# A change to a kernel

A Trainium2 kernel in Tile for eight cores. Each change is traced through the code before it is run; then its result is given, and at the end why.

## The inputs

From the reference program:

~~~python
kernel_name = 'mk_adaln_d1_jaxref_r4_f00bca'
~~~

The reference program's inputs, by name, type and shape, before any split over the cores:

~~~text
L0_attn_x: bfloat16 [4, 1024, 256]
L0_attn_rms_scale: bfloat16 [256]
L0_attn_split_scale: bfloat16 [256]
L0_attn_W_K: bfloat16 [256, 512]
L0_attn_W_ugg: bfloat16 [256, 1536]
L0_attn_W_out: bfloat16 [512, 256]
L0_ffn_Wg: bfloat16 [256, 8]
L0_ffn_bg: bfloat16 [8]
L0_ffn_W1: bfloat16 [8, 256, 1024]
L0_ffn_b1: bfloat16 [8, 1024]
L0_ffn_W2: bfloat16 [8, 1024, 256]
L0_ffn_b2: bfloat16 [8, 256]
L0_c: bfloat16 [4, 256]
L0_wmod: bfloat16 [256, 1536]
~~~

## The kernel

This version passes the check below.

~~~python
import concourse.bass as bass
import concourse.tile as tile
from concourse import mybir
from concourse.libnrt import (
    PhysicalAddress,
    get_dma_mask_from_physical,
    logical_to_physical_core_id,
)
from concourse.masks import make_identity
AF = mybir.ActivationFunctionType
ALU = mybir.AluOpType
BF = mybir.dt.bfloat16
F32 = mybir.dt.float32
U32 = mybir.dt.uint32
ET = mybir.EngineType
P = 128
T = 4
D = 256
NE = 8
GROUPS = [(0, 2), (2, 1), (3, 1)]
def input_shard_spec():
    return {
        "L0_attn_x": (("core_a", "core_b"), "hbm", None),
        "L0_c": (("core_a", "core_b"), None),
    }
def _route(arm, src_rank, dst_rank):
    base = arm.logical - arm.logical % 8
    s = logical_to_physical_core_id(base + src_rank, arm.node_id_4)
    d = logical_to_physical_core_id(base + dst_rank, arm.node_id_4)
    pa = PhysicalAddress.from_phys(d)
    return pa.pnc, pa.rid, get_dma_mask_from_physical(s, d)
def kernel(tc: tile.TileContext, ins: dict, outs: list) -> None:
    nc = tc.nc
    out = outs[0]
    chip = [list(range(8))]
    with (
        tc.tile_pool(name="sb", bufs=1) as sb,
        tc.tile_pool(name="wk", bufs=3) as wk,
        tc.tile_pool(name="ps", bufs=8, space=bass.MemoryType.PSUM) as psp,
    ):
        def bank(shape, dt=F32):
            return psp.tile(shape, dt, name="bank", tag="bank")
        cin = sb.tile([P, 4], F32, name="cin")
        allr = sb.tile([P, 8, T, D], BF, name="allr")
        nc.gpsimd.memset(cin[:], 0.0)
        cB = sb.tile([P, D], BF, name="cB")
        nc.scalar.dma_start(out=cB[:], in_=ins["L0_c"][0:1, :].to_broadcast([P, D]))
        x = sb.tile([P, T, D], BF, name="x")
        xv = ins["L0_attn_x"][0].rearrange("(t p) d -> p t d", p=P)
        nc.sync.dma_start(out=x[:, 0:2], in_=xv[:, 0:2])
        nc.sync.dma_start(out=x[:, 2:4], in_=xv[:, 2:4])
        wmod = sb.tile([P, 2, 6 * D], BF, name="wmod")
        wmv = ins["L0_wmod"][:, :].rearrange("(k p) n -> p k n", p=P)
        nc.scalar.dma_start(out=wmod[:, :, 0:512], in_=wmv[:, :, 0:512])
        stg = sb.tile([72, P], BF, name="stg")
        nc.gpsimd.memset(stg[:], 0.0)
        nc.gpsimd.dma_start(out=stg[0:64, :], in_=ins["L0_ffn_b1"][:, :].rearrange("e (j p) -> (e j) p", p=P))
        nc.gpsimd.dma_start(out=stg[64:66, :], in_=ins["L0_attn_rms_scale"][:].rearrange("(k p) -> k p", p=P))
        nc.gpsimd.dma_start(out=stg[66:68, :], in_=ins["L0_attn_split_scale"][:].rearrange("(k p) -> k p", p=P))
        watt = sb.tile([P, 2, 2048], BF, name="watt")
        nc.sync.dma_start(out=watt[:, :, 0:512], in_=ins["L0_attn_W_K"][:, :].rearrange("(k p) n -> p k n", p=P))
        nc.sync.dma_start(out=watt[:, :, 512:2048], in_=ins["L0_attn_W_ugg"][:, :].rearrange("(k p) n -> p k n", p=P))
        nc.sync.dma_start(out=wmod[:, :, 512:1536], in_=wmv[:, :, 512:1536])
        wout = sb.tile([P, 4, D], BF, name="wout")
        nc.sync.dma_start(out=wout[:], in_=ins["L0_attn_W_out"][:, :].rearrange("(k p) n -> p k n", p=P))
        wg = sb.tile([P, 2, NE], BF, name="wg")
        nc.gpsimd.dma_start(out=wg[:], in_=ins["L0_ffn_Wg"][:, :].rearrange("(k p) n -> p k n", p=P))
        bgB = sb.tile([P, NE], BF, name="bgB")
        nc.gpsimd.dma_start(out=bgB[:], in_=ins["L0_ffn_bg"][:].unsqueeze(0).to_broadcast([P, NE]))
        b2 = sb.tile([NE, D], BF, name="b2")
        nc.gpsimd.dma_start(out=b2[:], in_=ins["L0_ffn_b2"][:, :])
        w1 = [sb.tile([P, 2, 1024], BF, name=f"w1_{e}") for e in range(NE)]
        w2 = [sb.tile([P, 8, D], BF, name=f"w2_{e}") for e in range(NE)]
        for e in range(NE):
            nc.sync.dma_start(out=w1[e][:], in_=ins["L0_ffn_W1"][e].rearrange("(k p) f -> p k f", p=P))
            nc.sync.dma_start(out=w2[e][:], in_=ins["L0_ffn_W2"][e].rearrange("(k p) f -> p k f", p=P))
        ident = sb.tile([P, P], BF, name="ident")
        make_identity(nc, ident[:])
        mhalf = sb.tile([P, 4], F32, name="mhalf")
        nc.vector.memset(mhalf[:], -0.5)
        phalf = sb.tile([P, 4], F32, name="phalf")
        nc.vector.memset(phalf[:], 0.5)
        iota8 = sb.tile([P, NE], F32, name="iota8")
        for e in range(NE):
            nc.vector.memset(iota8[:, e : e + 1], float(e))
        Kt = [sb.tile([P, 513], F32, name=f"Kt{j}") for j in range(4)]
        for j in range(4):
            nc.gpsimd.memset(Kt[j][:, 0:1], 1.0)
        sg = sb.tile([P, D], BF, name="sg")
        nc.scalar.activation(sg[:], cB[:], AF.Sigmoid)
        sc = sb.tile([P, D], BF, name="sc")
        nc.vector.tensor_tensor(sc[:], cB[:], sg[:], op=ALU.mult)
        pt = bank([P, 2, P], BF)
        for k in range(2):
            nc.tensor.transpose(pt[:, k], sc[:, k * P : (k + 1) * P], ident[:])
        scT = sb.tile([P, 2, P], BF, name="scT")
        nc.vector.tensor_copy(scT[:], pt[:])
        def modrow(g):
            m = bank([P, 512])
            for k in range(2):
                nc.tensor.matmul(m[:], lhsT=scT[:, k], rhs=wmod[:, k, g * 512 : (g + 1) * 512], start=k == 0, stop=k == 1)
            return m
        saB = sb.tile([P, D], BF, name="saB")
        caB = sb.tile([P, D], BF, name="caB")
        m0 = modrow(0)
        nc.vector.tensor_copy(saB[:], m0[:, 0:D])
        nc.vector.tensor_scalar_add(caB[:], m0[:, D : 2 * D], 1.0)
        ptc = bank([P, 72], BF)
        nc.tensor.transpose(ptc[:], stg[:], ident[0:72, 0:72])
        cols = sb.tile([P, 72], F32, name="cols")
        nc.vector.tensor_copy(cols[:], ptc[:])
        ccol = sb.tile([P, 2], F32, name="ccol")
        nc.vector.tensor_tensor(ccol[:], cols[:, 64:66], cols[:, 66:68], op=ALU.mult)
        h = sb.tile([P, T, D], BF, name="h")
        xnT = sb.tile([P, 2, 512], BF, name="xnT")
        ptx = [bank([P, 512], BF) for _ in range(2)]
        def ln_stats(src_tiles, n):
            mv = wk.tile([P, n, 2], F32, name="mv")
            for i, s in enumerate(src_tiles):
                st = wk.tile([P, 6], F32, name="st")
                nc.vector.bn_stats(st[:], s)
                nc.vector.bn_aggr(mv[:, i], st[:])
            ve = wk.tile([P, n], F32, name="ve")
            nc.vector.tensor_scalar_add(ve[:], mv[:, :, 1], 1e-5)
            rs = wk.tile([P, n], F32, name="rs")
            nc.gpsimd.tensor_tensor(rs[:], ve[:], mhalf[:, 0:n], op=ALU.pow)
            return mv, rs
        for hp in range(2):
            ts = [2 * hp, 2 * hp + 1]
            mv, rs = ln_stats([x[:, t] for t in ts], 2)
            ss = wk.tile([P, 2], F32, name="ss")
            for i, t in enumerate(ts):
                xa = wk.tile([P, D], F32, name="xa")
                nc.vector.scalar_tensor_tensor(xa[:], x[:, t], mv[:, i, 0:1], caB[:], op0=ALU.subtract, op1=ALU.mult)
                nc.vector.scalar_tensor_tensor(h[:, t], xa[:], rs[:, i : i + 1], saB[:], op0=ALU.mult, op1=ALU.add)
                junk = wk.tile([P, D], BF, name="junk")
                nc.scalar.activation(junk[:], h[:, t], AF.Square, scale=1.0 / 16.0, accum_out=ss[:, i : i + 1])
            nrm = wk.tile([P, 2], F32, name="nrm")
            nc.gpsimd.tensor_tensor(nrm[:], ss[:], phalf[:, 0:2], op=ALU.pow)
            ne = wk.tile([P, 2], F32, name="ne")
            nc.vector.tensor_scalar_add(ne[:], nrm[:], 1e-8)
            rn = wk.tile([P, 2], F32, name="rn")
            nc.vector.reciprocal(rn[:], ne[:])
            for i, t in enumerate(ts):
                xn = wk.tile([P, D], BF, name="xn")
                nc.vector.tensor_scalar_mul(xn[:], h[:, t], rn[:, i : i + 1])
                for k in range(2):
                    nc.tensor.transpose(ptx[k][:, t * P : (t + 1) * P], xn[:, k * P : (k + 1) * P], ident[:])
        nc.vector.tensor_scalar_mul(xnT[:, 0], ptx[0][:], ccol[:, 0:1])
        nc.scalar.activation(xnT[:, 1], ptx[1][:], AF.Copy, scale=ccol[:, 1:2])
        o = [sb.tile([P, 512], BF, name=f"o{j}") for j in range(4)]
        ogs = [sb.tile([P, 512], BF, name=f"og{j}") for j in range(4)]
        us = [sb.tile([P, 512], BF, name=f"u{j}") for j in range(4)]
        gos = [sb.tile([P, 512], BF, name=f"go{j}") for j in range(4)]
        carry = sb.tile([P, 4], F32, name="carry")
        def proj(col):
            m = bank([P, 512])
            for k in range(2):
                nc.tensor.matmul(m[:], lhsT=watt[:, k, col : col + P], rhs=xnT[:, k], start=k == 0, stop=k == 1)
            return m
        for j in range(4):
            pk = proj(j * P)
            nc.scalar.activation(Kt[j][:, 1:513], pk[:], AF.Sigmoid)
            omk = wk.tile([P, 512], BF, name="omk")
            nc.scalar.activation(omk[:], pk[:], AF.Sigmoid, scale=-1.0)
            pg = proj(1024 + j * P)
            sgi = wk.tile([P, 512], BF, name="sgi")
            nc.scalar.activation(sgi[:], pg[:], AF.Sigmoid)
            pu = proj(512 + j * P)
            g2 = wk.tile([P, 512], BF, name="g2")
            nc.vector.tensor_tensor(g2[:], omk[:], sgi[:], op=ALU.mult)
            nc.vector.tensor_tensor(us[j][:], pu[:], g2[:], op=ALU.mult)
        for j in range(4):
            po = proj(1536 + j * P)
            nc.scalar.activation(gos[j][:], po[:], AF.Sigmoid)
        def clamp(dst, src):
            s1 = wk.tile([P, D], F32, name="s1")
            nc.vector.tensor_scalar(s1[:], src, 0.0, 0.5, op0=ALU.is_ge, op1=ALU.subtract)
            a1 = wk.tile([P, D], F32, name="a1")
            nc.scalar.activation(a1[:], src, AF.Abs, scale=2.0)
            nc.vector.scalar_tensor_tensor(dst, a1[:], 0.5, s1[:], op0=ALU.max, op1=ALU.mult)
        gaB = sb.tile([P, D], F32, name="gaB")
        gbB = sb.tile([P, D], F32, name="gbB")
        sbB = sb.tile([P, D], BF, name="sbB")
        cbB = sb.tile([P, D], BF, name="cbB")
        m1 = modrow(1)
        clamp(gaB[:], m1[:, 0:D])
        nc.vector.tensor_copy(sbB[:], m1[:, D : 2 * D])
        m2 = modrow(2)
        nc.vector.tensor_scalar_add(cbB[:], m2[:, 0:D], 1.0)
        clamp(gbB[:], m2[:, D : 2 * D])
        woutg = sb.tile([P, 4, D], BF, name="woutg")
        for j in range(4):
            nc.gpsimd.tensor_tensor(woutg[:, j], wout[:, j], gaB[:], op=ALU.mult)
        x2 = sb.tile([P, T, D], F32, name="x2")
        for t in range(T):
            nc.gpsimd.tensor_tensor(x2[:, t], h[:, t], gaB[:], op=ALU.mult)
            nc.gpsimd.tensor_tensor(x2[:, t], x2[:, t], x[:, t], op=ALU.add)
        with tc.collective(replica_groups=chip, shared_outs=[cin[:], allr[:]], sems=1 + len(GROUPS)) as cc:
            for arm in tc.SwitchCoreId([ET.Pool]):
                if arm.logical % 2 == 1:
                    _, _, m = _route(arm, arm.logical % 8 - 1, arm.logical % 8)
                    cc.wait_inc(cc.sems[0], bin(m).count("1"), acquire=[cin[:]])
            for j in range(4):
                nc.vector.tensor_tensor_scan(o[j][:], Kt[j][:, 0:512], us[j][:], cin[:, j : j + 1], op0=ALU.mult, op1=ALU.add)
                nc.vector.tensor_tensor(carry[:, j : j + 1], Kt[j][:, 512:513], o[j][:, 511:512], op=ALU.mult)
                nc.vector.tensor_tensor(ogs[j][:], o[j][:], gos[j][:], op=ALU.mult)
            for arm in tc.SwitchCoreId([ET.Pool]):
                r = arm.logical % 8
                if r % 2 == 0:
                    pid, rid, m = _route(arm, r, r + 1)
                    cc.remote_dma(cin[:], carry[:], remote_sem=cc.sems[0], pid=pid, routing_id=rid, dma_engine_mask=m)
            h2T = sb.tile([P, 2, 512], BF, name="h2T")
            acc = [sb.tile([P, D], F32, name=f"acc{t}") for t in range(T)]
            cw = [sb.tile([P, NE], F32, name=f"cw{t}") for t in range(T)]
            for t in range(T):
                py = bank([P, D])
                for j in range(4):
                    nc.tensor.matmul(py[:], lhsT=ogs[j][:, t * P : (t + 1) * P], rhs=woutg[:, j], start=j == 0, stop=j == 3)
                nc.vector.tensor_tensor(x2[:, t], x2[:, t], py[:], op=ALU.add)
                mv, rs = ln_stats([x2[:, t]], 1)
                xa = wk.tile([P, D], F32, name="xa")
                nc.vector.scalar_tensor_tensor(xa[:], x2[:, t], mv[:, 0, 0:1], cbB[:], op0=ALU.subtract, op1=ALU.mult)
                h2 = wk.tile([P, D], BF, name="h2")
                nc.vector.scalar_tensor_tensor(h2[:], xa[:], rs[:, 0:1], sbB[:], op0=ALU.mult, op1=ALU.add)
                pth = bank([P, 2, P], BF)
                for k in range(2):
                    nc.tensor.transpose(pth[:, k], h2[:, k * P : (k + 1) * P], ident[:])
                nc.scalar.activation(h2T[:, :, t * P : (t + 1) * P], pth[:], AF.Copy)
            for t in range(T):
                pl = bank([P, NE])
                for k in range(2):
                    nc.tensor.matmul(pl[:], lhsT=h2T[:, k, t * P : (t + 1) * P], rhs=wg[:, k], start=k == 0, stop=k == 1)
                lg = wk.tile([P, NE], F32, name="lg")
                nc.vector.tensor_tensor(lg[:], pl[:], bgB[:], op=ALU.add)
                v8 = wk.tile([P, 8], F32, name="v8")
                i8 = wk.tile([P, 8], U32, name="i8")
                nc.vector.max_with_indices(v8[:], i8[:], lg[:])
                f8 = wk.tile([P, 2], F32, name="f8")
                nc.vector.tensor_copy(f8[:], i8[:, 0:2])
                dl = wk.tile([P, 8], F32, name="dl")
                nc.vector.tensor_scalar(dl[:], v8[:], v8[:, 0:1], None, op0=ALU.subtract)
                sp = wk.tile([P, 8], F32, name="sp")
                sn = wk.tile([P, 8], F32, name="sn")
                nc.scalar.activation(sp[:], dl[:], AF.Sigmoid)
                nc.scalar.activation(sn[:], dl[:], AF.Sigmoid, scale=-1.0)
                rsn = wk.tile([P, 8], F32, name="rsn")
                nc.vector.reciprocal(rsn[:], sn[:])
                ex = wk.tile([P, 8], F32, name="ex")
                nc.vector.tensor_tensor(ex[:], sp[:], rsn[:], op=ALU.mult)
                z = wk.tile([P, 1], F32, name="z")
                nc.vector.reduce_sum(z[:], ex[:], axis=mybir.AxisListType.X)
                s2 = wk.tile([P, 1], F32, name="s2")
                nc.vector.tensor_tensor(s2[:], ex[:, 0:1], ex[:, 1:2], op=ALU.add)
                dn = wk.tile([P, 1], F32, name="dn")
                nc.vector.scalar_tensor_tensor(dn[:], z[:], 1e-8, s2[:], op0=ALU.mult, op1=ALU.add)
                rd = wk.tile([P, 1], F32, name="rd")
                nc.vector.reciprocal(rd[:], dn[:])
                w12 = wk.tile([P, 2], F32, name="w12")
                nc.vector.tensor_scalar_mul(w12[:], ex[:, 0:2], rd[:, 0:1])
                oh = wk.tile([P, NE], F32, name="oh")
                nc.vector.tensor_scalar(oh[:], iota8[:], f8[:, 0:1], w12[:, 0:1], op0=ALU.is_equal, op1=ALU.mult)
                oh2 = wk.tile([P, NE], F32, name="oh2")
                nc.vector.tensor_scalar(oh2[:], iota8[:], f8[:, 1:2], w12[:, 1:2], op0=ALU.is_equal, op1=ALU.mult)
                nc.vector.tensor_tensor(cw[t][:], oh[:], oh2[:], op=ALU.add)
                cwb = wk.tile([P, NE], BF, name="cwb")
                nc.vector.tensor_copy(cwb[:], cw[t][:])
                pcw = bank([NE, P], BF)
                nc.tensor.transpose(pcw[:], cwb[:], ident[:])
                cwT = wk.tile([NE, P], BF, name="cwT")
                nc.vector.tensor_copy(cwT[:], pcw[:])
                pb = bank([P, D])
                nc.tensor.matmul(pb[:], lhsT=cwT[:], rhs=b2[:], start=True, stop=True)
                nc.vector.tensor_copy(acc[t][:], pb[:])
            res = [sb.tile([P, n, D], BF, name=f"res{g}") for g, (_, n) in enumerate(GROUPS)]
            units = [(g, e) for g in range(len(GROUPS)) for e in range(NE)]
            hTs = {}
            def ffn1(g, e):
                t0, n = GROUPS[g]
                G = n * P
                hT = wk.tile([P, 8, 256], BF, name="hT")
                per = 512 // G
                for f0 in range(0, 8, per):
                    pf = bank([P, per, G])
                    for i in range(per):
                        f = f0 + i
                        for k in range(2):
                            nc.tensor.matmul(pf[:, i], lhsT=w1[e][:, k, f * P : (f + 1) * P], rhs=h2T[:, k, t0 * P : t0 * P + G], start=k == 0, stop=k == 1)
                    for i in range(per):
                        f = f0 + i
                        nc.scalar.activation(hT[:, f, 0:G], pf[:, i], AF.Gelu_apprx_tanh, bias=cols[:, e * 8 + f : e * 8 + f + 1])
                hTs[g, e] = hT
            def ffn2(g, e):
                t0, n = GROUPS[g]
                hT = hTs.pop((g, e))
                for i in range(n):
                    t = t0 + i
                    py = bank([P, D])
                    for f in range(8):
                        nc.tensor.matmul(py[:], lhsT=hT[:, f, i * P : (i + 1) * P], rhs=w2[e][:, f], start=f == 0, stop=f == 7)
                    nc.vector.scalar_tensor_tensor(acc[t][:], py[:], cw[t][:, e : e + 1], acc[t][:], op0=ALU.mult, op1=ALU.add)
            def finish(g):
                t0, n = GROUPS[g]
                for i in range(n):
                    t = t0 + i
                    fo = wk.tile([P, D], F32, name="fo")
                    nc.vector.tensor_tensor(fo[:], acc[t][:], gbB[:], op=ALU.mult)
                    nc.vector.tensor_tensor(res[g][:, i], fo[:], x2[:, t], op=ALU.add)
                for arm in tc.SwitchCoreId([ET.Pool]):
                    r = arm.logical % 8
                    if r == 0:
                        tot = sum(bin(_route(arm, q, 0)[2]).count("1") for q in range(1, 8))
                        cc.wait_inc(cc.sems[1 + g], tot, acquire=[allr[:, :, t0 : t0 + n]])
                    else:
                        pid, rid, m = _route(arm, r, 0)
                        cc.remote_dma(allr[:, r, t0 : t0 + n], res[g][:], remote_sem=cc.sems[1 + g], pid=pid, routing_id=rid, dma_engine_mask=m)
                for arm in tc.SwitchCoreId([ET.SP]):
                    if arm.logical % 8 == 0:
                        ov = out[:, :, :].rearrange("b (h t p) d -> p (b h) t d", h=2, p=P)
                        nc.sync.dma_start(out=ov[:, 0, t0 : t0 + n], in_=res[g][:])
                        for t in range(t0, t0 + n):
                            nc.sync.dma_start(out=ov[:, 1:8, t], in_=allr[:, 1:8, t])
            prev = None
            for u in units:
                ffn1(*u)
                if prev is not None:
                    ffn2(*prev)
                    if prev[1] == NE - 1:
                        finish(prev[0])
                prev = u
            ffn2(*prev)
            finish(prev[0])
~~~

## The check

Each version is built for the chip and then run in the instruction-level simulator with its race detector on. The run must end, and the outputs must be finite and agree with the reference within bounds. A version can fail by a data race, a semaphore race, a deadlock, NaN or inf, wrong values, a read of memory that it has not written, or a refusal by the build. The simulator fills memory that was never written with NaN and refuses most reads of bytes that still belong to an earlier tile. Tile gives a tile its slot at its first write; tiles of one tag take their slots in the order in which the code first writes them, while other ready work may be reordered; a deadlock over slots is found when the kernel is built.

## Change 1, to the kernel above

~~~diff
--- before.py
+++ after.py
@@ -17,7 +17,7 @@
 T = 4
 D = 256
 NE = 8
-GROUPS = [(0, 2), (2, 1), (3, 1)]
+GROUPS = [(0, 2), (2, 2)]
 def input_shard_spec():
     return {
         "L0_attn_x": (("core_a", "core_b"), "hbm", None),
@@ -40,238 +40,314 @@
     ):
         def bank(shape, dt=F32):
             return psp.tile(shape, dt, name="bank", tag="bank")
-        cin = sb.tile([P, 4], F32, name="cin")
+        cins = [sb.tile([P, 1], F32, name=f"cin{j}") for j in range(4)]
         allr = sb.tile([P, 8, T, D], BF, name="allr")
-        nc.gpsimd.memset(cin[:], 0.0)
-        cB = sb.tile([P, D], BF, name="cB")
-        nc.scalar.dma_start(out=cB[:], in_=ins["L0_c"][0:1, :].to_broadcast([P, D]))
+        for j in range(4):
+            nc.vector.memset(cins[j][:], 0.0)
+        cT = sb.tile([P, 2], BF, name="cT")
+        nc.scalar.dma_start(out=cT[:], in_=ins["L0_c"][0, :].rearrange("(k p) -> p k", p=P))
         x = sb.tile([P, T, D], BF, name="x")
         xv = ins["L0_attn_x"][0].rearrange("(t p) d -> p t d", p=P)
-        nc.sync.dma_start(out=x[:, 0:2], in_=xv[:, 0:2])
-        nc.sync.dma_start(out=x[:, 2:4], in_=xv[:, 2:4])
         wmod = sb.tile([P, 2, 6 * D], BF, name="wmod")
         wmv = ins["L0_wmod"][:, :].rearrange("(k p) n -> p k n", p=P)
+        nc.sync.dma_start(out=x[:, 0:2], in_=xv[:, 0:2])
         nc.scalar.dma_start(out=wmod[:, :, 0:512], in_=wmv[:, :, 0:512])
-        stg = sb.tile([72, P], BF, name="stg")
-        nc.gpsimd.memset(stg[:], 0.0)
-        nc.gpsimd.dma_start(out=stg[0:64, :], in_=ins["L0_ffn_b1"][:, :].rearrange("e (j p) -> (e j) p", p=P))
+        nc.sync.dma_start(out=x[:, 2:4], in_=xv[:, 2:4])
+        ident = sb.tile([P, P], BF, name="ident")
+        make_identity(nc, ident[:])
+        stg = sb.tile([68, P], BF, name="stg")
         nc.gpsimd.dma_start(out=stg[64:66, :], in_=ins["L0_attn_rms_scale"][:].rearrange("(k p) -> k p", p=P))
         nc.gpsimd.dma_start(out=stg[66:68, :], in_=ins["L0_attn_split_scale"][:].rearrange("(k p) -> k p", p=P))
-        watt = sb.tile([P, 2, 2048], BF, name="watt")
-        nc.sync.dma_start(out=watt[:, :, 0:512], in_=ins["L0_attn_W_K"][:, :].rearrange("(k p) n -> p k n", p=P))
-        nc.sync.dma_start(out=watt[:, :, 512:2048], in_=ins["L0_attn_W_ugg"][:, :].rearrange("(k p) n -> p k n", p=P))
-        nc.sync.dma_start(out=wmod[:, :, 512:1536], in_=wmv[:, :, 512:1536])
+        nc.scalar.dma_start(out=stg[0:64, :], in_=ins["L0_ffn_b1"][:, :].rearrange("e (j p) -> (e j) p", p=P))
+        wk_ = [sb.tile([P, 2, 512], BF, name=f"watt{i}") for i in range(4)]
+        uggv = ins["L0_attn_W_ugg"][:, :].rearrange("(k p) n -> p k n", p=P)
+        nc.sync.dma_start(out=wk_[0][:], in_=ins["L0_attn_W_K"][:, :].rearrange("(k p) n -> p k n", p=P))
+        nc.sync.dma_start(out=wk_[2][:], in_=uggv[:, :, 512:1024])
+        nc.sync.dma_start(out=wk_[1][:], in_=uggv[:, :, 0:512])
+        wmod2 = sb.tile([P, 2, 1024], BF, name="wmod2")
+        nc.sync.dma_start(out=wmod2[:], in_=wmv[:, :, 512:1536])
+        nc.sync.dma_start(out=wk_[3][:], in_=uggv[:, :, 1024:1536])
         wout = sb.tile([P, 4, D], BF, name="wout")
         nc.sync.dma_start(out=wout[:], in_=ins["L0_attn_W_out"][:, :].rearrange("(k p) n -> p k n", p=P))
         wg = sb.tile([P, 2, NE], BF, name="wg")
-        nc.gpsimd.dma_start(out=wg[:], in_=ins["L0_ffn_Wg"][:, :].rearrange("(k p) n -> p k n", p=P))
+        nc.sync.dma_start(out=wg[:], in_=ins["L0_ffn_Wg"][:, :].rearrange("(k p) n -> p k n", p=P))
         bgB = sb.tile([P, NE], BF, name="bgB")
-        nc.gpsimd.dma_start(out=bgB[:], in_=ins["L0_ffn_bg"][:].unsqueeze(0).to_broadcast([P, NE]))
+        nc.sync.dma_start(out=bgB[:], in_=ins["L0_ffn_bg"][:].unsqueeze(0).to_broadcast([P, NE]))
         b2 = sb.tile([NE, D], BF, name="b2")
-        nc.gpsimd.dma_start(out=b2[:], in_=ins["L0_ffn_b2"][:, :])
+        nc.sync.dma_start(out=b2[:], in_=ins["L0_ffn_b2"][:, :])
         w1 = [sb.tile([P, 2, 1024], BF, name=f"w1_{e}") for e in range(NE)]
         w2 = [sb.tile([P, 8, D], BF, name=f"w2_{e}") for e in range(NE)]
         for e in range(NE):
             nc.sync.dma_start(out=w1[e][:], in_=ins["L0_ffn_W1"][e].rearrange("(k p) f -> p k f", p=P))
             nc.sync.dma_start(out=w2[e][:], in_=ins["L0_ffn_W2"][e].rearrange("(k p) f -> p k f", p=P))
-        ident = sb.tile([P, P], BF, name="ident")
-        make_identity(nc, ident[:])
+        order = tc.manual_schedule(engines={ET.PE, ET.Activation, ET.DVE, ET.Pool})
+        order.__enter__()
         mhalf = sb.tile([P, 4], F32, name="mhalf")
         nc.vector.memset(mhalf[:], -0.5)
         phalf = sb.tile([P, 4], F32, name="phalf")
         nc.vector.memset(phalf[:], 0.5)
-        iota8 = sb.tile([P, NE], F32, name="iota8")
+        iota8 = sb.tile([P, T, NE], F32, name="iota8")
         for e in range(NE):
-            nc.vector.memset(iota8[:, e : e + 1], float(e))
+            nc.vector.memset(iota8[:, :, e : e + 1], float(e))
         Kt = [sb.tile([P, 513], F32, name=f"Kt{j}") for j in range(4)]
         for j in range(4):
-            nc.gpsimd.memset(Kt[j][:, 0:1], 1.0)
-        sg = sb.tile([P, D], BF, name="sg")
-        nc.scalar.activation(sg[:], cB[:], AF.Sigmoid)
-        sc = sb.tile([P, D], BF, name="sc")
-        nc.vector.tensor_tensor(sc[:], cB[:], sg[:], op=ALU.mult)
-        pt = bank([P, 2, P], BF)
+            nc.vector.memset(Kt[j][:, 0:1], 1.0)
+        wz = sb.tile([P, 512], BF, name="wz")
+        nc.vector.memset(wz[:], 0.0)
+        def warm(n):
+            pw = bank([P, 512])
+            for _ in range(n):
+                nc.tensor.matmul(pw[:], lhsT=wz[:, 0:P], rhs=wz[:], start=True, stop=True)
+        warm(8)
+        sg = sb.tile([P, 2], F32, name="sg")
+        nc.scalar.activation(sg[:], cT[:], AF.Sigmoid)
+        sc = sb.tile([P, 2], F32, name="sc")
+        hi = sb.tile([P, 2, P], BF, name="hi")
+        lo = sb.tile([P, 2, P], BF, name="lo")
+        slo = sb.tile([P, 2], F32, name="slo")
+        mvs = [wk.tile([P, 2, 2], F32, name=f"mv{hp}") for hp in range(2)]
+        rss = [wk.tile([P, 2], F32, name=f"rs{hp}") for hp in range(2)]
+        def stats(hp, srcs):
+            for i, s in enumerate(srcs):
+                st = wk.tile([P, 6], F32, name="st")
+                nc.vector.bn_stats(st[:], s)
+                nc.vector.bn_aggr(mvs[hp][:, i], st[:])
+            ve = wk.tile([P, 2], F32, name="ve")
+            nc.vector.tensor_scalar_add(ve[:], mvs[hp][:, :, 1], 1e-5)
+            nc.gpsimd.tensor_tensor(rss[hp][:], ve[:], mhalf[:, 0:2], op=ALU.pow)
+        stats(0, [x[:, 0], x[:, 1]])
+        nc.vector.tensor_tensor(sc[:], cT[:], sg[:], op=ALU.mult)
+        nc.vector.tensor_copy(hi[:], sc[:].unsqueeze(2).to_broadcast([P, 2, P]))
+        m0 = bank([P, 512])
         for k in range(2):
-            nc.tensor.transpose(pt[:, k], sc[:, k * P : (k + 1) * P], ident[:])
-        scT = sb.tile([P, 2, P], BF, name="scT")
-        nc.vector.tensor_copy(scT[:], pt[:])
-        def modrow(g):
-            m = bank([P, 512])
-            for k in range(2):
-                nc.tensor.matmul(m[:], lhsT=scT[:, k], rhs=wmod[:, k, g * 512 : (g + 1) * 512], start=k == 0, stop=k == 1)
-            return m
+            nc.tensor.matmul(m0[:], lhsT=hi[:, k], rhs=wmod[:, k, 0:512], start=k == 0, stop=k == 1)
         saB = sb.tile([P, D], BF, name="saB")
         caB = sb.tile([P, D], BF, name="caB")
-        m0 = modrow(0)
-        nc.vector.tensor_copy(saB[:], m0[:, 0:D])
-        nc.vector.tensor_scalar_add(caB[:], m0[:, D : 2 * D], 1.0)
-        ptc = bank([P, 72], BF)
-        nc.tensor.transpose(ptc[:], stg[:], ident[0:72, 0:72])
-        cols = sb.tile([P, 72], F32, name="cols")
+        nc.scalar.activation(saB[:], m0[:, 0:D], AF.Copy)
+        nc.scalar.activation(caB[:], m0[:, D : 2 * D], AF.Copy, bias=1.0)
+        stats(1, [x[:, 2], x[:, 3]])
+        zz = sb.tile([P, T, D], BF, name="zz")
+        h = sb.tile([P, T, D], BF, name="h")
+        xnT = sb.tile([P, 2, 512], BF, name="xnT")
+        ptx = [bank([P, 512], BF) for _ in range(2)]
+        sss = [wk.tile([P, 2], F32, name=f"ss{hp}") for hp in range(2)]
+        rns = [wk.tile([P, 2], F32, name=f"rn{hp}") for hp in range(2)]
+        def zrow(hp):
+            for i in range(2):
+                nc.vector.tensor_scalar(zz[:, 2 * hp + i], x[:, 2 * hp + i], mvs[hp][:, i, 0:1], rss[hp][:, i : i + 1], op0=ALU.subtract, op1=ALU.mult)
+        def hrow(hp):
+            s = slice(2 * hp, 2 * hp + 2)
+            nc.vector.tensor_tensor(h[:, s], zz[:, s], caB[:].unsqueeze(1).to_broadcast([P, 2, D]), op=ALU.mult)
+            nc.vector.tensor_tensor(h[:, s], h[:, s], saB[:].unsqueeze(1).to_broadcast([P, 2, D]), op=ALU.add)
+            for i in range(2):
+                junk = wk.tile([P, D], BF, name="junk")
+                nc.scalar.activation(junk[:], h[:, 2 * hp + i], AF.Square, scale=1.0 / 16.0, accum_out=sss[hp][:, i : i + 1])
+            nrm = wk.tile([P, 2], F32, name="nrm")
+            nc.gpsimd.tensor_tensor(nrm[:], sss[hp][:], phalf[:, 0:2], op=ALU.pow)
+            return nrm
+        def xnrow(hp, nrm):
+            ne = wk.tile([P, 2], F32, name="ne")
+            nc.vector.tensor_scalar_add(ne[:], nrm[:], 1e-8)
+            nc.vector.reciprocal(rns[hp][:], ne[:])
+            for i in range(2):
+                t = 2 * hp + i
+                xn = wk.tile([P, D], BF, name="xn")
+                nc.vector.tensor_scalar_mul(xn[:], h[:, t], rns[hp][:, i : i + 1])
+                for k in range(2):
+                    nc.tensor.transpose(ptx[k][:, t * P : (t + 1) * P], xn[:, k * P : (k + 1) * P], ident[:])
+        zrow(0)
+        nr0 = hrow(0)
+        ptc = bank([P, 68], BF)
+        nc.tensor.transpose(ptc[:], stg[:], ident[0:68, 0:68])
+        zrow(1)
+        nr1 = hrow(1)
+        cols = sb.tile([P, 68], F32, name="cols")
         nc.vector.tensor_copy(cols[:], ptc[:])
         ccol = sb.tile([P, 2], F32, name="ccol")
         nc.vector.tensor_tensor(ccol[:], cols[:, 64:66], cols[:, 66:68], op=ALU.mult)
-        h = sb.tile([P, T, D], BF, name="h")
-        xnT = sb.tile([P, 2, 512], BF, name="xnT")
-        ptx = [bank([P, 512], BF) for _ in range(2)]
-        def ln_stats(src_tiles, n):
-            mv = wk.tile([P, n, 2], F32, name="mv")
-            for i, s in enumerate(src_tiles):
-                st = wk.tile([P, 6], F32, name="st")
-                nc.vector.bn_stats(st[:], s)
-                nc.vector.bn_aggr(mv[:, i], st[:])
-            ve = wk.tile([P, n], F32, name="ve")
-            nc.vector.tensor_scalar_add(ve[:], mv[:, :, 1], 1e-5)
-            rs = wk.tile([P, n], F32, name="rs")
-            nc.gpsimd.tensor_tensor(rs[:], ve[:], mhalf[:, 0:n], op=ALU.pow)
-            return mv, rs
-        for hp in range(2):
-            ts = [2 * hp, 2 * hp + 1]
-            mv, rs = ln_stats([x[:, t] for t in ts], 2)
-            ss = wk.tile([P, 2], F32, name="ss")
-            for i, t in enumerate(ts):
-                xa = wk.tile([P, D], F32, name="xa")
-                nc.vector.scalar_tensor_tensor(xa[:], x[:, t], mv[:, i, 0:1], caB[:], op0=ALU.subtract, op1=ALU.mult)
-                nc.vector.scalar_tensor_tensor(h[:, t], xa[:], rs[:, i : i + 1], saB[:], op0=ALU.mult, op1=ALU.add)
-                junk = wk.tile([P, D], BF, name="junk")
-                nc.scalar.activation(junk[:], h[:, t], AF.Square, scale=1.0 / 16.0, accum_out=ss[:, i : i + 1])
-            nrm = wk.tile([P, 2], F32, name="nrm")
-            nc.gpsimd.tensor_tensor(nrm[:], ss[:], phalf[:, 0:2], op=ALU.pow)
-            ne = wk.tile([P, 2], F32, name="ne")
-            nc.vector.tensor_scalar_add(ne[:], nrm[:], 1e-8)
-            rn = wk.tile([P, 2], F32, name="rn")
-            nc.vector.reciprocal(rn[:], ne[:])
-            for i, t in enumerate(ts):
-                xn = wk.tile([P, D], BF, name="xn")
-                nc.vector.tensor_scalar_mul(xn[:], h[:, t], rn[:, i : i + 1])
-                for k in range(2):
-                    nc.tensor.transpose(ptx[k][:, t * P : (t + 1) * P], xn[:, k * P : (k + 1) * P], ident[:])
+        xnrow(0, nr0)
+        xnrow(1, nr1)
         nc.vector.tensor_scalar_mul(xnT[:, 0], ptx[0][:], ccol[:, 0:1])
         nc.scalar.activation(xnT[:, 1], ptx[1][:], AF.Copy, scale=ccol[:, 1:2])
         o = [sb.tile([P, 512], BF, name=f"o{j}") for j in range(4)]
         ogs = [sb.tile([P, 512], BF, name=f"og{j}") for j in range(4)]
         us = [sb.tile([P, 512], BF, name=f"u{j}") for j in range(4)]
         gos = [sb.tile([P, 512], BF, name=f"go{j}") for j in range(4)]
-        carry = sb.tile([P, 4], F32, name="carry")
-        def proj(col):
+        carry = [sb.tile([P, 1], F32, name=f"carry{j}") for j in range(4)]
+        def proj(i, j):
             m = bank([P, 512])
             for k in range(2):
-                nc.tensor.matmul(m[:], lhsT=watt[:, k, col : col + P], rhs=xnT[:, k], start=k == 0, stop=k == 1)
+                nc.tensor.matmul(m[:], lhsT=wk_[i][:, k, j * P : (j + 1) * P], rhs=xnT[:, k], start=k == 0, stop=k == 1)
             return m
-        for j in range(4):
-            pk = proj(j * P)
+        def gates(j):
+            pk = proj(0, j)
             nc.scalar.activation(Kt[j][:, 1:513], pk[:], AF.Sigmoid)
             omk = wk.tile([P, 512], BF, name="omk")
             nc.scalar.activation(omk[:], pk[:], AF.Sigmoid, scale=-1.0)
-            pg = proj(1024 + j * P)
+            pg = proj(2, j)
             sgi = wk.tile([P, 512], BF, name="sgi")
             nc.scalar.activation(sgi[:], pg[:], AF.Sigmoid)
-            pu = proj(512 + j * P)
+            pu = proj(1, j)
+            return omk, sgi, pu
+        def uprod(j, omk, sgi, pu):
             g2 = wk.tile([P, 512], BF, name="g2")
             nc.vector.tensor_tensor(g2[:], omk[:], sgi[:], op=ALU.mult)
             nc.vector.tensor_tensor(us[j][:], pu[:], g2[:], op=ALU.mult)
-        for j in range(4):
-            po = proj(1536 + j * P)
-            nc.scalar.activation(gos[j][:], po[:], AF.Sigmoid)
+        gaB = sb.tile([P, D], BF, name="gaB")
+        gbB = sb.tile([P, D], F32, name="gbB")
+        mcol = sb.tile([P, 4], F32, name="mcol")
+        def modrow2(col):
+            m = bank([P, D])
+            for k in range(2):
+                nc.tensor.matmul(m[:], lhsT=hi[:, k], rhs=wmod2[:, k, col : col + D], start=k == 0, stop=False)
+            for k in range(2):
+                nc.tensor.matmul(m[:], lhsT=lo[:, k], rhs=wmod2[:, k, col : col + D], start=False, stop=k == 1)
+            return m
         def clamp(dst, src):
             s1 = wk.tile([P, D], F32, name="s1")
             nc.vector.tensor_scalar(s1[:], src, 0.0, 0.5, op0=ALU.is_ge, op1=ALU.subtract)
             a1 = wk.tile([P, D], F32, name="a1")
             nc.scalar.activation(a1[:], src, AF.Abs, scale=2.0)
             nc.vector.scalar_tensor_tensor(dst, a1[:], 0.5, s1[:], op0=ALU.max, op1=ALU.mult)
-        gaB = sb.tile([P, D], F32, name="gaB")
-        gbB = sb.tile([P, D], F32, name="gbB")
-        sbB = sb.tile([P, D], BF, name="sbB")
-        cbB = sb.tile([P, D], BF, name="cbB")
-        m1 = modrow(1)
-        clamp(gaB[:], m1[:, 0:D])
-        nc.vector.tensor_copy(sbB[:], m1[:, D : 2 * D])
-        m2 = modrow(2)
-        nc.vector.tensor_scalar_add(cbB[:], m2[:, 0:D], 1.0)
-        clamp(gbB[:], m2[:, D : 2 * D])
+        g_0 = gates(0)
+        nc.vector.tensor_tensor(slo[:], sc[:], hi[:, :, 0], op=ALU.subtract)
+        nc.vector.tensor_copy(lo[:], slo[:].unsqueeze(2).to_broadcast([P, 2, P]))
+        mga = modrow2(0)
+        clamp(gaB[:], mga[:])
+        uprod(0, *g_0)
+        hg = sb.tile([P, T, D], BF, name="hg")
         woutg = sb.tile([P, 4, D], BF, name="woutg")
-        for j in range(4):
-            nc.gpsimd.tensor_tensor(woutg[:, j], wout[:, j], gaB[:], op=ALU.mult)
-        x2 = sb.tile([P, T, D], F32, name="x2")
-        for t in range(T):
-            nc.gpsimd.tensor_tensor(x2[:, t], h[:, t], gaB[:], op=ALU.mult)
-            nc.gpsimd.tensor_tensor(x2[:, t], x2[:, t], x[:, t], op=ALU.add)
-        with tc.collective(replica_groups=chip, shared_outs=[cin[:], allr[:]], sems=1 + len(GROUPS)) as cc:
+        gaBB = gaB[:].unsqueeze(1).to_broadcast([P, 2, D])
+        for q in range(2):
+            s = slice(2 * q, 2 * q + 2)
+            nc.gpsimd.tensor_tensor(woutg[:, s], wout[:, s], gaBB, op=ALU.mult)
+        for q in range(2):
+            s = slice(2 * q, 2 * q + 2)
+            nc.gpsimd.tensor_tensor(hg[:, s], h[:, s], gaBB, op=ALU.mult)
+        g_1 = gates(1)
+        uprod(1, *g_1)
+        g_2 = gates(2)
+        with tc.collective(replica_groups=chip, shared_outs=[c[:] for c in cins] + [allr[:]], sems=4 + len(GROUPS)) as cc:
             for arm in tc.SwitchCoreId([ET.Pool]):
                 if arm.logical % 2 == 1:
                     _, _, m = _route(arm, arm.logical % 8 - 1, arm.logical % 8)
-                    cc.wait_inc(cc.sems[0], bin(m).count("1"), acquire=[cin[:]])
+                    for j in range(4):
+                        cc.wait_inc(cc.sems[j], bin(m).count("1"), acquire=[cins[j][:]])
+            def scan(j):
+                nc.vector.tensor_tensor_scan(o[j][:], Kt[j][:, 0:512], us[j][:], cins[j][:], op0=ALU.mult, op1=ALU.add)
+                nc.vector.tensor_tensor(carry[j][:], Kt[j][:, 512:513], o[j][:, 511:512], op=ALU.mult)
+            def og(j):
+                nc.vector.tensor_tensor(ogs[j][:], o[j][:], gos[j][:], op=ALU.mult)
+            scan(0)
+            uprod(2, *g_2)
+            scan(1)
+            g_3 = gates(3)
+            uprod(3, *g_3)
+            scan(2)
             for j in range(4):
-                nc.vector.tensor_tensor_scan(o[j][:], Kt[j][:, 0:512], us[j][:], cin[:, j : j + 1], op0=ALU.mult, op1=ALU.add)
-                nc.vector.tensor_tensor(carry[:, j : j + 1], Kt[j][:, 512:513], o[j][:, 511:512], op=ALU.mult)
-                nc.vector.tensor_tensor(ogs[j][:], o[j][:], gos[j][:], op=ALU.mult)
+                po = proj(3, j)
+                nc.scalar.activation(gos[j][:], po[:], AF.Sigmoid)
+            junk = wk.tile([P, 1], F32, name="junk1")
+            nc.scalar.activation(junk[:], mhalf[:, 0:1], AF.Gelu_apprx_tanh)
+            og(0)
+            scan(3)
+            og(1)
+            og(2)
+            og(3)
             for arm in tc.SwitchCoreId([ET.Pool]):
                 r = arm.logical % 8
                 if r % 2 == 0:
                     pid, rid, m = _route(arm, r, r + 1)
-                    cc.remote_dma(cin[:], carry[:], remote_sem=cc.sems[0], pid=pid, routing_id=rid, dma_engine_mask=m)
+                    for j in range(4):
+                        cc.remote_dma(cins[j][:], carry[j][:], remote_sem=cc.sems[j], pid=pid, routing_id=rid, dma_engine_mask=m)
+            pmc = bank([P, 4])
+            for i in range(4):
+                for k in range(2):
+                    nc.tensor.matmul(pmc[:, i : i + 1], lhsT=wmod2[:, k, 256 + i * P : 256 + (i + 1) * P], rhs=hi[:, k, 0:1], start=k == 0, stop=k == 1)
+            nc.scalar.activation(mcol[:, 0:2], pmc[:, 0:2], AF.Copy)
+            nc.scalar.activation(mcol[:, 2:4], pmc[:, 2:4], AF.Copy, bias=1.0)
             h2T = sb.tile([P, 2, 512], BF, name="h2T")
+            x2 = sb.tile([P, T, D], F32, name="x2")
+            z2 = sb.tile([P, T, D], BF, name="z2")
+            px = [bank([P, 2, D]) for _ in range(2)]
+            for hp in range(2):
+                ts = slice(2 * hp, 2 * hp + 2)
+                nc.tensor.matmul(px[hp][:], lhsT=ident[:], rhs=x[:, ts], start=True, stop=False)
+                nc.tensor.matmul(px[hp][:], lhsT=ident[:], rhs=hg[:, ts], start=False, stop=False)
+            for j in range(4):
+                for t in range(T):
+                    nc.tensor.matmul(px[t // 2][:, t % 2], lhsT=ogs[j][:, t * P : (t + 1) * P], rhs=woutg[:, j], start=False, stop=j == 3 and t % 2 == 1)
+            for hp in range(2):
+                stats(hp, [px[hp][:, 0], px[hp][:, 1]])
+            for hp in range(2):
+                nmr = wk.tile([P, 1], F32, name="nmr")
+                nc.vector.scalar_tensor_tensor(nmr[:], mvs[hp][:, 1, 0:1], -1.0, rss[hp][:, 1:2], op0=ALU.mult, op1=ALU.mult)
+                nc.scalar.activation(z2[:, 2 * hp + 1], px[hp][:, 1], AF.Identity, bias=nmr[:], scale=rss[hp][:, 1:2])
+                nc.vector.tensor_scalar(z2[:, 2 * hp], px[hp][:, 0], mvs[hp][:, 0, 0:1], rss[hp][:, 0:1], op0=ALU.subtract, op1=ALU.mult)
+                pth = [bank([P, 256], BF) for _ in range(2)]
+                for i in range(2):
+                    for k in range(2):
+                        nc.tensor.transpose(pth[k][:, i * P : (i + 1) * P], z2[:, 2 * hp + i, k * P : (k + 1) * P], ident[:])
+                s = slice(hp * 256, hp * 256 + 256)
+                nc.scalar.activation(h2T[:, 0, s], pth[0][:], AF.Identity, bias=mcol[:, 0:1], scale=mcol[:, 2:3])
+                nc.vector.tensor_scalar(h2T[:, 1, s], pth[1][:], mcol[:, 3:4], mcol[:, 1:2], op0=ALU.mult, op1=ALU.add)
+            for hp in range(2):
+                nc.scalar.activation(x2[:, 2 * hp : 2 * hp + 2], px[hp][:], AF.Copy)
+            mgb = modrow2(768)
+            clamp(gbB[:], mgb[:])
             acc = [sb.tile([P, D], F32, name=f"acc{t}") for t in range(T)]
-            cw = [sb.tile([P, NE], F32, name=f"cw{t}") for t in range(T)]
+            cw = sb.tile([P, T, NE], F32, name="cw")
+            pl = bank([P, T, NE])
             for t in range(T):
-                py = bank([P, D])
-                for j in range(4):
-                    nc.tensor.matmul(py[:], lhsT=ogs[j][:, t * P : (t + 1) * P], rhs=woutg[:, j], start=j == 0, stop=j == 3)
-                nc.vector.tensor_tensor(x2[:, t], x2[:, t], py[:], op=ALU.add)
-                mv, rs = ln_stats([x2[:, t]], 1)
-                xa = wk.tile([P, D], F32, name="xa")
-                nc.vector.scalar_tensor_tensor(xa[:], x2[:, t], mv[:, 0, 0:1], cbB[:], op0=ALU.subtract, op1=ALU.mult)
-                h2 = wk.tile([P, D], BF, name="h2")
-                nc.vector.scalar_tensor_tensor(h2[:], xa[:], rs[:, 0:1], sbB[:], op0=ALU.mult, op1=ALU.add)
-                pth = bank([P, 2, P], BF)
                 for k in range(2):
-                    nc.tensor.transpose(pth[:, k], h2[:, k * P : (k + 1) * P], ident[:])
-                nc.scalar.activation(h2T[:, :, t * P : (t + 1) * P], pth[:], AF.Copy)
+                    nc.tensor.matmul(pl[:, t], lhsT=h2T[:, k, t * P : (t + 1) * P], rhs=wg[:, k], start=k == 0, stop=k == 1)
+            lg = sb.tile([P, T, NE], F32, name="lg")
+            nc.vector.tensor_tensor(lg[:], pl[:], bgB[:].unsqueeze(1).to_broadcast([P, T, NE]), op=ALU.add)
+            v8 = sb.tile([P, T, 8], F32, name="v8")
+            i8 = sb.tile([P, T, 8], U32, name="i8")
             for t in range(T):
-                pl = bank([P, NE])
-                for k in range(2):
-                    nc.tensor.matmul(pl[:], lhsT=h2T[:, k, t * P : (t + 1) * P], rhs=wg[:, k], start=k == 0, stop=k == 1)
-                lg = wk.tile([P, NE], F32, name="lg")
-                nc.vector.tensor_tensor(lg[:], pl[:], bgB[:], op=ALU.add)
-                v8 = wk.tile([P, 8], F32, name="v8")
-                i8 = wk.tile([P, 8], U32, name="i8")
-                nc.vector.max_with_indices(v8[:], i8[:], lg[:])
-                f8 = wk.tile([P, 2], F32, name="f8")
-                nc.vector.tensor_copy(f8[:], i8[:, 0:2])
-                dl = wk.tile([P, 8], F32, name="dl")
-                nc.vector.tensor_scalar(dl[:], v8[:], v8[:, 0:1], None, op0=ALU.subtract)
-                sp = wk.tile([P, 8], F32, name="sp")
-                sn = wk.tile([P, 8], F32, name="sn")
-                nc.scalar.activation(sp[:], dl[:], AF.Sigmoid)
-                nc.scalar.activation(sn[:], dl[:], AF.Sigmoid, scale=-1.0)
-                rsn = wk.tile([P, 8], F32, name="rsn")
-                nc.vector.reciprocal(rsn[:], sn[:])
-                ex = wk.tile([P, 8], F32, name="ex")
-                nc.vector.tensor_tensor(ex[:], sp[:], rsn[:], op=ALU.mult)
-                z = wk.tile([P, 1], F32, name="z")
-                nc.vector.reduce_sum(z[:], ex[:], axis=mybir.AxisListType.X)
-                s2 = wk.tile([P, 1], F32, name="s2")
-                nc.vector.tensor_tensor(s2[:], ex[:, 0:1], ex[:, 1:2], op=ALU.add)
-                dn = wk.tile([P, 1], F32, name="dn")
-                nc.vector.scalar_tensor_tensor(dn[:], z[:], 1e-8, s2[:], op0=ALU.mult, op1=ALU.add)
-                rd = wk.tile([P, 1], F32, name="rd")
-                nc.vector.reciprocal(rd[:], dn[:])
-                w12 = wk.tile([P, 2], F32, name="w12")
-                nc.vector.tensor_scalar_mul(w12[:], ex[:, 0:2], rd[:, 0:1])
-                oh = wk.tile([P, NE], F32, name="oh")
-                nc.vector.tensor_scalar(oh[:], iota8[:], f8[:, 0:1], w12[:, 0:1], op0=ALU.is_equal, op1=ALU.mult)
-                oh2 = wk.tile([P, NE], F32, name="oh2")
-                nc.vector.tensor_scalar(oh2[:], iota8[:], f8[:, 1:2], w12[:, 1:2], op0=ALU.is_equal, op1=ALU.mult)
-                nc.vector.tensor_tensor(cw[t][:], oh[:], oh2[:], op=ALU.add)
-                cwb = wk.tile([P, NE], BF, name="cwb")
-                nc.vector.tensor_copy(cwb[:], cw[t][:])
-                pcw = bank([NE, P], BF)
-                nc.tensor.transpose(pcw[:], cwb[:], ident[:])
-                cwT = wk.tile([NE, P], BF, name="cwT")
+                nc.vector.max_with_indices(v8[:, t], i8[:, t], lg[:, t])
+            f8 = sb.tile([P, T, 2], F32, name="f8")
+            nc.vector.tensor_copy(f8[:], i8[:, :, 0:2])
+            dl = sb.tile([P, T, 8], F32, name="dl")
+            nc.vector.tensor_tensor(dl[:], v8[:], v8[:, :, 0:1].to_broadcast([P, T, 8]), op=ALU.subtract)
+            th = sb.tile([P, T, 8], F32, name="th")
+            nc.scalar.activation(th[:], dl[:], AF.Tanh, scale=0.5)
+            oh = sb.tile([P, T, NE], F32, name="oh")
+            nc.vector.tensor_tensor(oh[:], iota8[:], f8[:, :, 0:1].to_broadcast([P, T, NE]), op=ALU.is_equal)
+            oh2 = sb.tile([P, T, NE], F32, name="oh2")
+            nc.vector.tensor_tensor(oh2[:], iota8[:], f8[:, :, 1:2].to_broadcast([P, T, NE]), op=ALU.is_equal)
+            omt = sb.tile([P, T, 8], F32, name="omt")
+            nc.vector.tensor_scalar(omt[:], th[:], -1.0, 1.0, op0=ALU.mult, op1=ALU.add)
+            rom = sb.tile([P, T, 8], F32, name="rom")
+            nc.vector.reciprocal(rom[:], omt[:])
+            ex = sb.tile([P, T, 8], F32, name="ex")
+            nc.vector.scalar_tensor_tensor(ex[:], th[:], 1.0, rom[:], op0=ALU.add, op1=ALU.mult)
+            z = sb.tile([P, T, 1], F32, name="z")
+            nc.vector.reduce_sum(z[:], ex[:], axis=mybir.AxisListType.X)
+            s2 = sb.tile([P, T, 1], F32, name="s2")
+            nc.vector.tensor_tensor(s2[:], ex[:, :, 0:1], ex[:, :, 1:2], op=ALU.add)
+            dn = sb.tile([P, T, 1], F32, name="dn")
+            nc.vector.scalar_tensor_tensor(dn[:], z[:], 1e-8, s2[:], op0=ALU.mult, op1=ALU.add)
+            rd = sb.tile([P, T, 1], F32, name="rd")
+            nc.vector.reciprocal(rd[:], dn[:])
+            w12 = sb.tile([P, T, 2], F32, name="w12")
+            nc.vector.tensor_tensor(w12[:], ex[:, :, 0:2], rd[:].to_broadcast([P, T, 2]), op=ALU.mult)
+            nc.vector.tensor_tensor(oh[:], oh[:], w12[:, :, 0:1].to_broadcast([P, T, NE]), op=ALU.mult)
+            nc.vector.tensor_tensor(oh2[:], oh2[:], w12[:, :, 1:2].to_broadcast([P, T, NE]), op=ALU.mult)
+            nc.vector.tensor_tensor(cw[:], oh[:], oh2[:], op=ALU.add)
+            cwb = sb.tile([P, T, NE], BF, name="cwb")
+            nc.vector.tensor_copy(cwb[:], cw[:])
+            def acc_init():
+                pcw = bank([NE, T, P], BF)
+                for t in range(T):
+                    nc.tensor.transpose(pcw[:, t], cwb[:, t], ident[:])
+                cwT = sb.tile([NE, T, P], BF, name="cwT")
                 nc.vector.tensor_copy(cwT[:], pcw[:])
-                pb = bank([P, D])
-                nc.tensor.matmul(pb[:], lhsT=cwT[:], rhs=b2[:], start=True, stop=True)
-                nc.vector.tensor_copy(acc[t][:], pb[:])
+                for t in range(T):
+                    pb = bank([P, D])
+                    nc.tensor.matmul(pb[:], lhsT=cwT[:, t], rhs=b2[:], start=True, stop=True)
+                    nc.vector.tensor_copy(acc[t][:], pb[:])
             res = [sb.tile([P, n, D], BF, name=f"res{g}") for g, (_, n) in enumerate(GROUPS)]
             units = [(g, e) for g in range(len(GROUPS)) for e in range(NE)]
             hTs = {}
@@ -298,7 +374,7 @@
                     py = bank([P, D])
                     for f in range(8):
                         nc.tensor.matmul(py[:], lhsT=hT[:, f, i * P : (i + 1) * P], rhs=w2[e][:, f], start=f == 0, stop=f == 7)
-                    nc.vector.scalar_tensor_tensor(acc[t][:], py[:], cw[t][:, e : e + 1], acc[t][:], op0=ALU.mult, op1=ALU.add)
+                    nc.vector.scalar_tensor_tensor(acc[t][:], py[:], cw[:, t, e : e + 1], acc[t][:], op0=ALU.mult, op1=ALU.add)
             def finish(g):
                 t0, n = GROUPS[g]
                 for i in range(n):
@@ -323,6 +399,8 @@
             prev = None
             for u in units:
                 ffn1(*u)
+                if u == (0, 1):
+                    acc_init()
                 if prev is not None:
                     ffn2(*prev)
                     if prev[1] == NE - 1:
@@ -330,3 +408,4 @@
                 prev = u
             ffn2(*prev)
             finish(prev[0])
+            order.__exit__(None, None, None)
~~~

### Trace

1. Hunks in order.
 - `GROUPS` goes from three groups to two, `(0, 2), (2, 2)`.
 - `cin` splits into four `[P,1]` tiles. `c` is loaded transposed into `cT [P,2]`. `stg` shrinks to 68 rows with no memset. `watt` becomes `wk_[0..3]`, and `wmod2` is added.
 - `manual_schedule` fixes the order of PE, Activation, DVE and Pool. `warm(8)` is added.
 - The modulation uses `hi`/`lo`, and layer norm uses persistent `mvs`/`rss`.
 - The scan is interleaved with the gates. The collective has `4 + len(GROUPS)` semaphores, and there are four carry transfers.
 - The attention output accumulates in two `px` banks, `mcol` supplies column modulation, and the router is batched over T.
 - `cw` indexing changes and `acc_init` moves into the unit loop.

2. `stg`: is every row written after the memset is gone? `stg[0:64]`, `stg[64:66]` and `stg[66:68]` make 68, and the transpose uses `ident[0:68, 0:68]`. The largest bias column is `7*8+7 = 63`, and `ccol` reads 64..67. All bytes are written.

3. Weight slices. The old `proj(1024 + j*P)` was ugg column 512, now `wk_[2]` from `uggv[:, :, 512:1024]`. Old 512 is ugg 0, now `wk_[1]`. Old 1536 is ugg 1024, now `wk_[3]`. `wmod2` starts at 512: `modrow2(0)` is the old `m1[:, 0:D]`, `256 + i*P` for i=0,1 is the old `sbB`, for i=2,3 the old `cbB` (with `bias=1.0`), and 768 is the old second half of `m2`. Only `wmod[:, :, 0:512]` is written, and only it is read.

4. `cT`: partition p holds c[p] and c[128+p]; the source has a strided last dim. The Trainium skill's DMA page says such a dim lowers to one descriptor per element: 256 of them, far below 65,535. `hi[:, k]` is silu(c) repeated along 128 columns, so the matmul gives the same row on every partition. `slo` is written before `lo`, and `lo` before `modrow2(0)`.

5. PSUM accumulation in `px[hp]`: `[P,2,256]` fp32 is 2048 bytes, one bank. The `start=True` matmul with `x[:, ts]` writes all 512 columns. Can a later start clear a partial sum? The `hg` matmul and all sixteen `ogs` matmuls have `start=False`, and nothing else starts in that bank while it is live. The missing `stop` for t even is harmless on a chip, since the Trainium skill's PSUM page reports that `last_mm` has no observable effect on hardware. In `pmc`, `pl` and `pf`, each column group finishes before the next one's start clears bits, and is never added to again.

6. Bank collision: ACT reads `px[hp][:, 1]` while DVE reads `px[hp][:, 0]`, the same bank. Tile's bank tracker serialises two engines on one bank of one tensor, so the pair is ordered.

7. Does the fixed order deadlock over eight `bank` slots? Early tiles are `pw`, `m0`, `ptc`, `ptx` ×2, then `pk, pg, pu`. `ptx` frees through DVE/ACT before the gates are needed. In the middle, `pu` of j=2 lives until `uprod(2)`, behind `scan(0)`; on odd cores `scan(0)` waits for the even neighbour's carry, which depends on no odd core's scan. `gates(3)` then adds three and `po` four. Each is consumed by work that needs no later matmul. Next come `pmc`, two `px`, four `pth`: seven, and `pmc` frees at the `mcol` copies. At the end, unit (0,0) takes four `pf`, (0,1) four more, then `pcw`; the Gelus free `pf` without needing `pcw`. `pcw` needs `cwb`, all earlier on DVE. No cycle.

8. `wk` slots, three each. `xn` is written four times; the fourth needs the first pair's transposes, which precede it on PE. `omk`/`sgi` of j=3 reuse the j=0 slot, free after `uprod(0)`. `hT(0,2)` is the third live at most. `mvs`/`rss` are rewritten by the second `stats`, after `zrow` read them, a dependency Tile tracks.

9. Pool order: the four odd-core waits come after `woutg` and `hg`; nothing that an odd core needs before its carry stands behind them. Even cores issue four transfers, the last once `carry[3]` exists, then the later pows. No odd core's scan gates an even core's carry transfer here.

10. Semaphores. The carries use `cc.sems[j]` for j=0..3, but `finish` is unchanged and still uses `cc.sems[1 + g]`, that is 1 and 2. Indices 4 and 5 are allocated and unused. Can one wait be met by the other's increments? Carry transfers increment on `r + 1`, odd cores only. `finish` transfers increment on rank 0 only. Core 0 is even, receives no carry and executes no carry wait; odd cores receive no result transfer. On core 0, `sems[1]` therefore sees just group 0 from ranks 1..7, and `sems[2]` just group 1. On each odd core, `sems[1]` sees one carry. The physical counters do not mix. The bookkeeping of `wait_inc` across two switches is not printed; the passing code's four odd arms each wait on `sems[0]` with their own count, so separate arms at least do not add up.

11. Shapes in `finish`: group 1 has n=2, t0=2; `res1 [P,2,D]`, `allr[:, r, 2:4]` and the per-t output copies cover t=2,3. In `ffn1`, G=256 and per=2 for both groups.

12. Values. tanh(d/2) gives (1+t)/(1−t) = e^d; with d very negative, t=−1 and the denominator is 2, so no infinity. `nmr` is −mean·rstd, matching the DVE branch. Each `h2T` half takes its own shift and scale column. `h`, `hg`, `gaB` and `z2` have extra bf16 roundings; a near-tie in routing could flip, while the sign-sensitive gates gain `lo`. Rounding alone does not show a failure.

13. Collective and operands: `cins` are memset by DVE before the collective, and `shared_outs` lists all four plus `allr`. GpSimd gets only SBUF operands. `order.__exit__` comes inside the collective block, so the two contexts interleave; how the builder treats that is not printed.

14. Weighing: no certain fault appears. The riskiest new access is the reuse of `cc.sems[1]` and `cc.sems[2]`, closed by `if r % 2 == 0:` sending only to `r + 1` and by `_route(arm, r, 0)` sending only to rank 0. Residual risk lies in semaphore bookkeeping and bf16 routing flips. The version is expected to pass.

Verdict before the run: it passes the check (chance of passing: 66 in 100).

### Result

The version failed with a semaphore race.

~~~text
concourse.bass_interp.WorkerRaceCondition: Worker process crashed during simulation: 1 (exit code 1)
Worker 1 raised bass_rust.SemaphoreRace: core 6 (I-3096) increments semaphore 102:collective_1_88 from 16 to 24 and is ordered neither after DVE's earlier waits for it nor after every update those waits counted: on hardware it may be what one of them saw instead.
~~~

## Trying a fix

The message says that core 6 raises one slot from 16 to 24 and that nothing orders this after DVE's waits or the updates they counted. Change 1 puts the carry waits on `cc.sems[j]`, j = 0..3, while `finish` still takes `cc.sems[1 + g]`, slots 1 and 2. Step 10 dismissed the reuse, but the join pads the arms without a carry wait up to the largest count, so core 0's `scan(1)` and `scan(2)` on DVE wait on slots that ranks 1..7 raise with results. Core 6, even, waits for no carry, so its result is unordered against those waits. Receiver core 0 and the split of the 16 are likely, not printed. The results need slots that no carry wait touches: the allocated, unused 4 and 5. Wait and send must both move.

~~~diff
--- before.py
+++ after.py
@@ -387,8 +387,8 @@
                     if r == 0:
                         tot = sum(bin(_route(arm, q, 0)[2]).count("1") for q in range(1, 8))
-                        cc.wait_inc(cc.sems[1 + g], tot, acquire=[allr[:, :, t0 : t0 + n]])
+                        cc.wait_inc(cc.sems[4 + g], tot, acquire=[allr[:, :, t0 : t0 + n]])
                     else:
                         pid, rid, m = _route(arm, r, 0)
-                        cc.remote_dma(allr[:, r, t0 : t0 + n], res[g][:], remote_sem=cc.sems[1 + g], pid=pid, routing_id=rid, dma_engine_mask=m)
+                        cc.remote_dma(allr[:, r, t0 : t0 + n], res[g][:], remote_sem=cc.sems[4 + g], pid=pid, routing_id=rid, dma_engine_mask=m)
                 for arm in tc.SwitchCoreId([ET.SP]):
                     if arm.logical % 8 == 0:
~~~

Slots 0..3 then carry only the four carries and slots 4 and 5 only the results of groups 0 and 1, so no result can reach a slot on which a scan waits. `sems=4 + len(GROUPS)` already allocates six, and the counts stay as they were. The patch adds no buffer and no wait. What remains is a fault that the race hid: the output copies, the context exit inside the collective, or values moved by the bf16 roundings. Chance of passing: 87 in 100.

The patched version passed the check.

The pass confirms that results on slots of their own end the race. It does not test the padding step by step, and the patched version was not run on a chip. The patch cures the fault: wait and send move together to slots already allocated, no order is added, and nothing of change 1 is given up. Results on `cc.sems[g]` with carries on `cc.sems[len(GROUPS) + j]` would separate them too.

## Why change 1 failed

The deciding rule is settled from the tools' source: a dependent after a Switch join waits for the largest announced total, on padded cores too. The starting kernel was protected because its carry alone used slot 0 and results began at slot 1.

On a chip, only the checker objects on this reading: core 0's `cins` hold just local zeros that no peer writes, so an early count releases nothing stale.

The trace in hindsight. Step 10 went wrong. It saw the shared slots, then closed with "receives no carry and executes no carry wait" and "The physical counters do not mix." It assumed that an arm without `wait_inc` leaves its core's semaphore untouched. The scans are written outside the arms and run on all eight cores after the join. Asking what core 0's scan waits for would have shown the padded wait. The slots noted there as unused pointed to the slip.

Step 14 repeated the closure through `if r % 2 == 0:`, which limits senders but not the padding.

Step 9 was false in treating `wait_inc` as holding Pool's queue. By default it executes nothing. Its conclusion survives.

To carry over. When a change gives a collective more semaphore slots, list every user of each index, and count a wait on every core whose code after a Switch join touches a buffer acquired in only some arms. Where two protocols share one slot, an increment that a wait did not count must be ordered after that wait or after the increments that the wait counted.
